# Channel normalisation, overlapping-window attention, and a convolutional feed-forward map

A Trainium2 kernel in raw Bass, and a series of changes to it. Each change is traced through the code, then its result is given.

The kernel runs three stages: `norm_stage` writes normalised pixels `xhat` and their factors `rnorm`, `attention_stage` runs four-head attention over overlapping 16×16 windows, and `map_stage` applies the convolutional part. `attention_stage` walks 38 strips of 19 windows: SP moves strips and key chunks, PE multiplies, the scalar engine takes exponentials and copies `P` out, DVE takes row maxima and adds residuals, and Pool forms `Y` and gathers windows into `ACCO`. `XH` has two slots, chosen by strip parity; a strip is loaded there, updated in place by `residual`, and stored to `x2map` in two column halves. Explicit semaphores order the engines, in `attention_stage` with absolute counts from `n(s, per, off)`, and `hold` is a wait followed by an increment of a progress semaphore.

## The inputs

The reference program's inputs, by name, type and shape:

~~~text
x: float32 [2, 96, 256, 256]
L0_conv_norm1_w: float32 [96]
L0_conv_norm1_b: float32 [96]
L0_conv_wq: float32 [96, 64]
L0_conv_wk: float32 [96, 64]
L0_conv_wv: float32 [96, 96]
L0_conv_wproj: float32 [96, 96]
L0_conv_norm2_w: float32 [96]
L0_conv_norm2_b: float32 [96]
L0_conv_fc1_w: float32 [96, 192]
L0_conv_fc1_b: float32 [192]
L0_conv_dw_w: float32 [192, 1, 5, 5]
L0_conv_dw_b: float32 [192]
L0_conv_fc2_w: float32 [192, 96]
L0_conv_fc2_b: float32 [96]
L0_ffn_W1: float32 [384, 96]
L0_ffn_b1: float32 [384]
L0_ffn_W2: float32 [96, 384]
L0_ffn_b2: float32 [96]
~~~

## The kernel

This version passes the check below. Parts that the changes do not touch are left out, as marked.

~~~python
import concourse.bass as bass
from concourse import mybir
from contextlib import ExitStack
import numpy as np
B, C, H, W = 2, 96, 256, 256
HEADS, DQ, DV = 4, 16, 24
MLP, FFN = 192, 384
PATCH, STEP = 16, 14
NPOS = 19
LAST = NPOS - 1
PULL = LAST * STEP - (H - PATCH)
NSTRIP = B * NPOS
TOK = PATCH * W
PT = PATCH * PATCH
HP = H + 4
NCH = 16
CW = TOK // NCH
fp32, bf16, fp16, fp8 = mybir.dt.float32, mybir.dt.bfloat16, mybir.dt.float16, mybir.dt.float8e5
ALU, ACT, AX = mybir.AluOpType, mybir.ActivationFunctionType, mybir.AxisListType
def hold(eng, passed, signal, count):
    eng.wait_ge(signal, count)
    eng.sem_inc(passed, 1)
def norm_stage(nc, x, ident, stat_sel, bcast_sel, xhat, rnorm, nblk=B * H * W // TOK):
    ctx = ExitStack()
    with ctx:
        def sb(name, shape, dt=fp32):
            return ctx.enter_context(nc.sbuf_tensor(name, shape, dt))
        def sem(name):
            return ctx.enter_context(nc.semaphore(name))
        X = [sb(f"X{i}", [C, TOK]) for i in range(2)]
        XH = [sb(f"XH{i}", [C, TOK]) for i in range(2)]
        SQ = sb("SQ", [C, 4, 2 * CW])
        STD = sb("STD", [C, CW])
        VR = sb("VR", [C, CW])
        RCP = sb("RCP", [C, 2, CW])
        RES = sb("RES", [C, 2, CW])
        PART = sb("PART", [C, CW], bf16)
        RB = sb("RB", [C, CW], bf16)
        EPS = sb("EPS", [C, 2])
        SSEL = sb("SSEL", [C, NCH, C])
        MEANW = sb("MEANW", [C, C])
        BSEL32 = sb("BSEL32", [C, NCH, C])
        BSEL = sb("BSEL", [C, NCH, C], bf16)
        P = ctx.enter_context(nc.psum_tensor("P0", [128, 8, 512], fp32))
# ... lines 45 to 51 left out
        VSTEPS = 7
        BPI = H * W // TOK
# ... lines 54 to 59 left out
        def _(sp):
            for dst, src in ((SSEL[:, :, :], stat_sel), (BSEL32[:, :, :], bcast_sel), (MEANW[:, :], ident[2, 0:C, 0:C])):
                sp.dma_start(dst, src).then_inc(w_loaded, 16)
            sp.sem_inc(stored[1], 16)
            for i in range(2):
                sp.dma_start(X[i][:, :], xv[:, 0, i * TOK:(i + 1) * TOK]).then_inc(x_loaded[i], 16)
            def where(i):
                b = sp.snap(i // BPI)
                return b, nc.s_assert_within(sp.snap(i - b * BPI), 0, BPI - 1, **in_image)
            with sp.Fori(0, nblk // 2 - 1) as k:
                for par in range(2):
# ... lines 71 to 74 left out
                    sp.dma_start(X[par][:, :], xv[:, bass.ds(b2, 1), bass.ds(i2 * TOK, TOK)].rearrange("c a n -> c (a n)"))\
                      .then_inc(x_loaded[par], 16)
                    hold(sp, sp_passed, dve_rn, i + 1)
                    sp.dma_start(rv[:, bass.ds(b0, 1), bass.ds(i0, 1), :].rearrange("c a i n -> c (a i n)"), RCP[0:NCH, 1, :])\
                      .then_inc(r_stored, 16)
                    hold(sp, sp_passed, dve_xh, i * 8 + 8)
                    sp.dma_start(xhat[:, bass.ds(b0, 1), bass.ds(i0 * TOK, TOK)].rearrange("c a n -> c (a n)"), XH[par][:, :])\
                      .then_inc(stored[par], 16)
            for par in range(2):
                i = nblk - 2 + par
# ... lines 85 to 87 left out
                sp.wait_ge(dve_xh, i * 8 + 8)
                sp.dma_start(xhat[:, b, j * TOK:(j + 1) * TOK], XH[par][:, :]).then_inc(stored[par], 16)
            sp.wait_ge(r_stored, 16 * nblk)
            for par in range(2):
                sp.wait_ge(stored[par], 16 * (nblk // 2 + par))
        def pipeline(eng, front, back):
            front(0, 0, None)
# ... lines 95 to 104 left out
        def _(pe):
            T = nc.tensor
            pe.wait_ge(w_loaded, 48)
            pe.wait_ge(dve_init, 1)
            def front(par, i, k):
                pe.wait_ge(x_loaded[par], 16 if k is None else k * 16 + 16)
                def mean(j):
                    T.matmul(P[0:C, j % 4, :], MEANW[:, :], X[par][:, pair(j)], start=True, stop=True).then_inc(pe_mean, 1)
# ... lines 113 to 133 left out
        def _(act):
            A = nc.scalar
            act.wait_ge(dve_init, 1)
            def front(par, i, k):
                for j in range(8):
                    act.wait_ge(dve_cen, i * 8 + (j + 1))
                    if j >= 4:
                        act.wait_ge(pe_var, i * 8 + (j - 3))
                    A.activation(SQ[:, j % 4, :], XH[par][:, pair(j)], ACT.Square).then_inc(act_sq, 1)
                act.wait_ge(pe_var, i * 8 + 8)
                A.activation(STD[:, :], P[0:C, 4 + par, 0:CW], ACT.Sqrt, bias=EPS[:, 0:1]).then_inc(act_std, 1)
# ... lines 145 to 148 left out
        def _(dve):
            V = nc.vector
# ... lines 151 to 154 left out
            def centre(par, i):
                for j in range(8):
                    dve.wait_ge(pe_mean, i * 8 + (j + 1))
                    V.tensor_tensor(XH[par][:, pair(j)], X[par][:, pair(j)], P[0:C, j % 4, :], ALU.subtract).then_inc(dve_cen, 1)
            def chain(par, i):
                v0 = i * VSTEPS
                steps = [0]
                def small(ins):
                    steps[0] += 1
                    ins.then_inc(dve_step, 1)
                    dve.wait_ge(dve_step, v0 + steps[0])
# ... lines 166 to 181 left out
            def back(par, i):
                for j in range(8):
                    dve.wait_ge(pe_bc, i * 8 + (j + 1))
                    V.tensor_tensor(XH[par][:, pair(j)], XH[par][:, pair(j)], P[0:C, 6 + j % 2, :], ALU.mult).then_inc(dve_xh, 1)
            centre(0, 0)
            chain(0, 0)
            with dve.Fori(0, nblk // 2 - 1) as k:
                i = dve.snap(k * 2)
                dve.wait_ge(stored[1], k * 16 + 16)
                centre(1, i + 1)
                back(0, i)
                chain(1, i + 1)
                dve.wait_ge(stored[0], k * 16 + 16)
                centre(0, i + 2)
                back(1, i + 1)
                chain(0, i + 2)
            dve.wait_ge(stored[1], (nblk // 2) * 16)
            centre(1, nblk - 1)
            back(0, nblk - 2)
            chain(1, nblk - 1)
            back(1, nblk - 1)
QK_STEP = {2: 0, 3: 2, 4: 4, 5: 6, 6: 8, 7: 10, 0: 15, 1: 17}
OUT_STEP = {4: 1, 5: 3, 6: 5, 7: 7, 0: 12, 1: 14, 2: 16, 3: 18}
GROUPS = ((0, 5), (5, 10), (10, 15), (15, NPOS))
GROUP_STEP = (6, 11, 16, 1)
NCK = 8
CKC = W // NCK
CK = CKC * PATCH
def attention_stage(nc, xhat, rnorm, n1w, n1b, wq, wk, wv, wproj, ident, share, qrows, sums, x2map, nstrip=NSTRIP):
    ctx = ExitStack()
    with ctx:
        def sb(name, shape, dt=fp32):
            return ctx.enter_context(nc.sbuf_tensor(name, shape, dt))
        def sem(name):
            return ctx.enter_context(nc.semaphore(name))
        XH = sb("XHS", [C, 2, PATCH, W])
        RN = sb("RNS", [C, PATCH, W])
        Y = sb("Y", [C + 1, W, PATCH])
        QS = sb("QS", [128, TOK])
        KS = sb("KS", [128, TOK])
        QB = sb("QB", [128, TOK], bf16)
        KB = sb("KB", [128, TOK], bf16)
        ACCO = sb("ACCO", [128, W, PATCH])
        OS = sb("OS", [128, NPOS, PT])
        RB = sb("RBC", [128, 2, 5, PT])
        RS = sb("RSC", [128, 2, 5 * 8])
        SH = sb("SH", [128, NPOS * 8])
        TOP = sb("TOP", [128, 5 * STEP * STEP])
        TOP0 = sb("TOPA", [128, 2 * STEP])
        EDGE = sb("EDGE", [128, 5 * 2 * PATCH])
        EDGE0 = sb("EDGEA", [128, STEP * PATCH])
        WQKV = sb("WQKV", [C + 1, 2 * 128])
        RAW = sb("RAW", [C, 2 * 128])
        NW = sb("NW", [C, 2])
        WP = sb("WP", [128, C])
        IDN = sb("IDN", [128, 128])
        MSK = sb("MSK", [128, 1])
        QF = sb("QF", [128, PT])
        V = sb("V", [128, 2, 2, 128])
        NM = sb("NM", [128, 2, 128])
        PROB = sb("PROB", [128, 2, 4, 2 * PT])
        P = ctx.enter_context(nc.psum_tensor("P1", [128, 8, 512], fp32))
        B_S, B_ST, B_O, B_MV, B_CK = (0, 1, 2, 0), (3, 4), 5, 6, 7
# ... lines 245 to 254 left out
        W_LOADS = 5 + 3 + HEADS
        PADS = 32
        NWINS = nstrip * NPOS
# ... lines 258 to 265 left out
        def counter(eng, k):
            if k is None:
                return lambda s, per, off: s * per + off
            base = {}
            def count(s, per, off):
                if per not in base:
                    base[per] = eng.snap(k * (2 * per))
                return base[per] + (s * per + off)
            return count
        def strips(eng, body):
            body(0, counter(eng, None), None, False, True)
            with eng.Fori(0, nstrip // 2 - 1) as k:
                n = counter(eng, k)
                body(1, n, k, True, True)
                body(2, n, k, True, True)
            body(nstrip - 1, counter(eng, None), None, True, False)
        block = ctx.enter_context(nc.Block())
        @block.sync
        def _(sp):
            def load(dst, src):
                sp.dma_start(dst, src).then_inc(w_loaded, 16)
            load(NW[:, 0:1], n1w.rearrange("(c a) -> c a", a=1))
            load(NW[:, 1:2], n1b.rearrange("(c a) -> c a", a=1))
            load(IDN[:, :], ident[0, :, :])
            load(MSK[:, :], qrows)
            load(SH[:, :], share[0, :, :])
            sp.wait_ge(dve_init, 1)
            load(heads(RAW, 0)[:, :, 0:DQ], wq.rearrange("c (h d) -> c h d", h=HEADS))
            load(heads(RAW, 0)[:, :, DQ:2 * DQ], wk.rearrange("c (h d) -> c h d", h=HEADS))
            load(heads(RAW, 128)[:, :, 0:DV], wv.rearrange("c (h d) -> c h d", h=HEADS))
            for h in range(HEADS):
                load(WP[32 * h:32 * h + DV, :], wproj[h * DV:(h + 1) * DV, :])
            flat = lambda t: t.rearrange("c r w -> c (r w)")
            x0 = xhat[:, 0, 0:TOK].rearrange("c (r w) -> c r w", w=W)
            for side in range(2):
                half = slice(side * (W // 2), (side + 1) * (W // 2))
                sp.dma_start(XH[:, 0, :, half], x0[:, :, half]).then_inc(x_loaded, 16)
            sp.dma_start(flat(RN[:, :, :]), rnorm[0:1, 0:TOK].to_broadcast([C, TOK])).then_inc(rn_loaded, 16)
            zrow = ACCO[0:C, 0:B * 2 * W // PATCH, :].rearrange("c x r -> c (x r)").rearrange("c (b n) -> c b n", b=B)
            sp.dma_start(x2map[:, :, 0:2 * W], zrow).then_inc(stored, 16)
            sp.dma_start(x2map[:, :, (H + 2) * W:(H + 4) * W], zrow).then_inc(stored, 16)
            x2rows = x2map.rearrange("c b (h w) -> c b h w", w=W)
            def place(s, k):
                if k is None:
                    return s // NPOS, s % NPOS, min(s % NPOS * STEP, H - PATCH)
                u = sp.snap(k * 2 + s)
                b = sp.snap(u // NPOS)
                i = nc.s_assert_within(sp.snap(u - b * NPOS), 0, LAST, **in_image)
                return b, i, nc.s_assert_within(sp.snap(i * STEP - (i // LAST) * PULL), 0, H - PATCH, **in_image)
            def keys(s, n, c):
                hold(sp, sp_passed, act_qs, n(s, NCK, c + 1))
                for h in range(HEADS):
                    sp.dma_start(KS[32 * h:32 * h + DQ, ck(c)], QS[32 * h + DQ:32 * h + 2 * DQ, ck(c)]).then_inc(ks_loaded[c % 4], 16)
            def spread(s, n, q, first):
                j0, j1 = GROUPS[q]
                sl, nw = q % 2, j1 - j0
                hold(sp, sp_passed, act_os, n(s, NPOS, j1))
                for h in range(HEADS):
                    sp.dma_start(RS[32 * h:32 * h + 32, sl, 0:8 * nw],
                                 OS[32 * h + DV:32 * h + DV + 1, j0:j1, :].rearrange("a j t -> a (j t)").rearrange("a (p e) -> a p e", p=32))\
                      .then_inc(sums_in, 16)
                if not first:
                    hold(sp, sp_passed, pool_grp, n(s, 4, q - 1))
                hold(sp, sp_passed, dve_rsh, n(s, 4, q + 1))
                sp.dma_start(sums[sl, 0:HEADS * PT * nw].rearrange("(p e) -> p e", p=128), RS[:, sl, 0:8 * nw]).then_inc(recip_out, 16)
                hold(sp, sp_passed, recip_out, n(s, 64, 16 * q + 16))
                for h in range(HEADS):
                    sp.dma_start(RB[32 * h:32 * h + 32, sl, 0:nw, :].rearrange("p j t -> p (j t)"),
                                 sums[sl:sl + 1, h * PT * nw:(h + 1) * PT * nw].to_broadcast([32, PT * nw])).then_inc(rb_loaded, 16)
            def store(s, k, side):
                b, i, r = place(s, k)
                half = slice(side * (W // 2), (side + 1) * (W // 2))
                src = XH[:, s % 2, :, half]
                if k is None:
                    dst = x2rows[:, b, 2 + r:2 + r + PATCH, half]
                else:
                    dst = x2rows[:, bass.ds(b, 1), bass.ds(nc.s_assert_within(sp.snap(r + 2), 2, H - PATCH + 2, **in_image), PATCH), half]\
                        .rearrange("c a r w -> c (a r) w")
                sp.dma_start(dst, src).then_inc(stored, 16)
            def fetch(s, k, side):
                b, i, r = next_place(s, k)
                half = slice(side * (W // 2), (side + 1) * (W // 2))
                if k is None:
                    src = xhat[:, b, r * W:r * W + TOK].rearrange("c (r w) -> c r w", w=W)
                else:
                    tok = bass.ds(nc.s_assert_within(sp.snap(r * W), 0, (H - PATCH) * W, **in_image), TOK)
                    src = xhat[:, bass.ds(b, 1), tok].rearrange("c a (r w) -> (c a) r w", w=W)
                sp.dma_start(XH[:, (s + 1) % 2, :, half], src[:, :, half]).then_inc(x_loaded, 16)
            def next_place(s, k):
                return place(s + 1, k)
            def body(s, n, k, prev, follow):
                keys(s, n, 2)
                if prev:
                    spread(s - 1, n, 3, False)
                    b, i, r = place(s, k)
                    sp.dma_start(SH[:, :], share[i, :, :] if k is None else share[bass.ds(i, 1), :, :].rearrange("a p e -> (a p) e"))\
                      .then_inc(sh_loaded, 16)
                if follow:
                    b, i, r = next_place(s, k)
                    hold(sp, sp_passed, pool_y, n(s, NCK, NCK))
                    src = rnorm[b:b + 1, r * W:r * W + TOK] if k is None else \
                        rnorm[bass.ds(b, 1), bass.ds(nc.s_assert_within(sp.snap(r * W), 0, (H - PATCH) * W, **in_image), TOK)]
                    sp.dma_start(flat(RN[:, :, :]), src.to_broadcast([C, TOK])).then_inc(rn_loaded, 16)
                keys(s, n, 3)
                keys(s, n, 4)
                spread(s, n, 0, not prev)
                keys(s, n, 5)
                hold(sp, sp_passed, stored, n(s, 32, PADS - 16 if prev else PADS))
                if prev:
                    hold(sp, sp_passed, dve_out, n(s, NCK, 0))
                    store(s - 1, k, 1)
                if follow:
                    fetch(s, k, 0)
                keys(s, n, 6)
                hold(sp, sp_passed, stored, n(s, 32, PADS))
                if follow:
                    fetch(s, k, 1)
                keys(s, n, 7)
                spread(s, n, 1, not prev)
                if follow:
                    keys(s + 1, n, 0)
                spread(s, n, 2, False)
                if follow:
                    keys(s + 1, n, 1)
                hold(sp, sp_passed, dve_out, n(s, NCK, 4))
                store(s, k, 0)
            n0 = counter(sp, None)
            keys(0, n0, 0)
            keys(0, n0, 1)
            strips(sp, body)
            last = nstrip - 1
            spread(last, n0, 3, False)
            sp.wait_ge(dve_out, nstrip * NCK)
            sp.wait_ge(stored, PADS + 32 * last + 16)
            store(last, None, 1)
            sp.wait_ge(stored, PADS + 32 * nstrip)
        @block.gpsimd
        def _(pool):
            G = nc.gpsimd
            def fresh_y(s, n, c, first):
                x = slice(c * CKC, (c + 1) * CKC)
                if c == 0:
                    hold(pool, pool_passed, x_loaded, n(s, 32, 32))
                    hold(pool, pool_passed, rn_loaded, n(s, 16, 16))
                if not first:
                    hold(pool, pool_passed, pe_v, n(s - 1, NPOS, last_win(c) + 1))
                G.tensor_tensor(Y[0:C, x, :], XH[:, s % 2, :, x].rearrange("c r w -> c w r"), RN[:, :, x].rearrange("c r w -> c w r"),
                                ALU.mult).then_inc(pool_y, 1)
            split = lambda t, m: t.rearrange("p (x r) -> p x r", r=m)
            o_all = OS[:, :, :].rearrange("p j (x r) -> p j x r", r=PATCH)
            r_all = [RB[:, i, :, :].rearrange("p j (x r) -> p j x r", r=PATCH) for i in range(2)]
            def group(s, n, q, kind, step, prev):
                j0, j1 = GROUPS[q]
                jm = min(j1, LAST)
                nw = jm - j0
                o, r = o_all, r_all[q % 2]
                hold(pool, pool_passed, rb_loaded, n(s, 256, 64 * q + 64))
                if prev or q > 0:
                    hold(pool, pool_passed, pool_grp, n(s, 4, q))
                if prev:
                    hold(pool, pool_passed, pe_out, n(s - 1, NCK, (3, 5, 7, 8)[q]))
                elif q == 0:
                    pool.wait_ge(stored, PADS)
                x0 = STEP * j0 + 2
                acc = ACCO[:, x0:x0 + STEP * nw, :].rearrange("p (j x) r -> p j x r", x=STEP)
                pieces = [(acc, o[:, j0:jm, 2:PATCH, :], r[:, 0:nw, 2:PATCH, :],
                           lambda m: TOP[:, 0:nw * STEP * m].rearrange("p (j x r) -> p j x r", x=STEP, r=m))]
# ... lines 433 to 444 left out
                def put(ins):
                    done[0] += 1
                    ins.then_inc(pool_step, 1)
                def settle():
                    hold(pool, pool_passed, pool_step, step + done[0])
# ... lines 450 to 470 left out
                return done[0]
            def body(s, n, kind, kind_before, step, prev, follow):
                if prev:
                    step += group(s - 1, n, 3, kind_before, step, s > 1)
                step += group(s, n, 0, kind, step, prev)
                step += group(s, n, 1, kind, step, prev)
                if follow:
                    for c in range(4):
                        fresh_y(s + 1, n, c, False)
                step += group(s, n, 2, kind, step, prev)
                if follow:
                    for c in range(4, NCK):
                        fresh_y(s + 1, n, c, False)
                return step
            KINDS = [0 if i == 0 else 2 if i == LAST else 1 for i in range(NPOS)]
            STEPS_MID = (2 + 6) + (1 + 6) + (1 + 3) + (1 + 3)
# ... lines 487 to 512 left out
        def _(pe):
            T = nc.tensor
# ... lines 515 to 519 left out
            def queries_keys(s, n, c, outs):
                pe.wait_ge(pool_y, n(s, NCK, c + 1))
                if c > 0 or s > 0:
                    pe.wait_ge(act_qs, n(s, NCK, c))
                if outs is not None:
                    pe.wait_ge(dve_out, outs)
                T.matmul(P[:, B_CK, :], WQKV[:, 0:128], yf[:, ck(c)], start=True, stop=True).then_inc(pe_qk, 1)
            def project(s, n, c, kept, outs):
                pe.wait_ge(pool_grp, n(s, 4, c // 2 + 1))
                pe.wait_ge(act_qs, kept)
                if outs is not None:
                    pe.wait_ge(dve_out, outs)
                T.matmul(P[0:C, B_CK, :], WP[:, :], af[:, ck(c)], start=True, stop=True).then_inc(pe_out, 1)
            def values(j):
                for half in range(2):
                    v = T.matmul(P[:, B_MV, PT + half * 128:PT + half * 128 + 128], yf[:, win(j, half * 128, half * 128 + 128)],
                                 WQKV[:, 128:256], start=True, stop=True)
                v.then_inc(pe_v, 1)
            def scores(j, *hs):
                for half in range(2):
                    for h in hs:
                        hr = slice(32 * h, 32 * h + 32)
                        m = T.matmul(P[:, B_S[h], half * PT:(half + 1) * PT],
                                     QB[hr, win(j, half * 128, half * 128 + 128)], KB[hr, win(j)], start=True, stop=True)
                m.then_inc(pe_s, 1)
            def maxima():
                for half in range(2):
                    m = T.transpose(P[:, B_MV, half * 128:half * 128 + 128], NM[:, half, :], IDN[:, :])
                m.then_inc(pe_mt, 1)
            def scores_t(j, pair):
                for half in range(2):
                    for h in (2 * pair, 2 * pair + 1):
                        hr = slice(32 * h, 32 * h + 32)
                        m = T.matmul(P[:, B_ST[h % 2], half * PT:(half + 1) * PT],
                                     KS[hr, win(j, half * 128, half * 128 + 128)], QF[hr, :], start=True, stop=True)
                m.then_inc(pe_st, 1)
            def weigh(par):
                for half in range(2):
                    for h in range(HEADS):
                        m = T.matmul(P[32 * h:32 * h + 32, B_O, 0:PT], V[:, par, half, 32 * h:32 * h + 32],
                                     PROB[:, par, h, half * PT:(half + 1) * PT],
                                     start=(half == 0), stop=(half == 1))
                m.then_inc(pe_pv, 1)
            def body(s, n, k, prev, follow):
                kept, outs = 2, -4
                for j in range(NPOS):
                    par = (s * NPOS + j) % 2
                    more = follow or j < LAST
                    nj = (j + 1) % NPOS
                    pe.wait_ge(dve_max, n(s, 4 * NPOS, 4 * j + 4))
                    pe.wait_ge(act_v, n(s, NPOS, j + 1))
                    maxima()
                    if more:
                        pe.wait_ge(dve_kb, n(s, NCK, NCK * ((j + 1) // NPOS) + first_new(nj) + 1))
                        scores(nj, 0, 1, 2)
                    for c, at in QK_STEP.items():
                        if at == j and (c > 1 or follow):
                            queries_keys(s + (c < 2), n, c, n(s, NCK, outs) if prev or outs > 0 else None)
                            kept += 1
                    for c, at in OUT_STEP.items():
                        if at == j and (c < 4 or prev):
                            project(s - (c > 3), n, c, n(s, NCK, kept), n(s, NCK, outs) if prev or outs > 0 else None)
                            outs += 1
                        elif at == j:
                            outs += 1
                    pe.wait_ge(dve_qf, n(s, NPOS, j + 1))
                    if prev or j > 0:
                        pe.wait_ge(act_exp, n(s, 4 * NPOS, 4 * j))
                    scores_t(j, 0)
                    if more:
                        pe.wait_ge(dve_max, n(s, 4 * NPOS, 4 * j + 5))
                        scores(nj, 3)
                    if prev or j > 0:
                        if prev or j > 1:
                            pe.wait_ge(act_os, n(s, NPOS, j - 1))
                        weigh(1 - par)
                    if more:
                        values(nj)
                    pe.wait_ge(act_exp, n(s, 4 * NPOS, 4 * j + 2))
                    scores_t(j, 1)
            n0 = counter(pe, None)
            queries_keys(0, n0, 0, None)
            queries_keys(0, n0, 1, None)
            pe.wait_ge(dve_kb, 1)
            scores(0, 0, 1, 2)
            values(0)
            pe.wait_ge(dve_max, 1)
            scores(0, 3)
            strips(pe, body)
            last = nstrip - 1
            pe.wait_ge(act_exp, 4 * NWINS)
            pe.wait_ge(act_os, NWINS - 1)
            weigh((NWINS - 1) % 2)
            for c in range(4, NCK):
                project(last, n0, c, nstrip * NCK, last * NCK + c)
        @block.scalar
        def _(act):
            A = nc.scalar
            def keep_qk(s, n, c, first):
                act.wait_ge(pe_qk, n(s, NCK, c + 1))
                if not first:
                    act.wait_ge(dve_qf, n(s - 1, NPOS, last_win(c) + 1))
                A.activation(QS[:, ck(c)], P[:, B_CK, :], ACT.Copy).then_inc(act_qs, 1)
            def keep_v(s, n, j, par):
                act.wait_ge(pe_v, n(s, NPOS, j + 1))
                A.activation(V[:, par, :, :], P[:, B_MV, PT:2 * PT].rearrange("p (a c) -> p a c", a=2), ACT.Copy).then_inc(act_v, 1)
            def keep_o(s, n, j, first):
                act.wait_ge(pe_pv, n(s, NPOS, j + 1))
# ... lines 628 to 630 left out
                A.activation(OS[:, j, :], P[:, B_O, 0:PT], ACT.Copy).then_inc(act_os, 1)
            def body(s, n, k, prev, follow):
                for j in range(NPOS):
                    par = (s * NPOS + j) % 2
                    for c, at in QK_STEP.items():
                        if at == j and (c > 1 or follow):
                            keep_qk(s + (c < 2), n, c, not prev and c > 1)
                    for u in range(4):
                        if u == 2:
                            if prev and j == 0:
                                keep_o(s - 1, n, LAST, k is None and s == 1)
                            elif j > 0:
                                keep_o(s, n, j - 1, not prev)
                            if follow or j < LAST:
                                keep_v(s, n, j + 1, 1 - par)
                        if u % 2 == 0:
                            act.wait_ge(pe_st, n(s, 2 * NPOS, 2 * j + u // 2 + 1))
                        A.activation(PROB[:, par, u, :], P[:, B_ST[u % 2], :], ACT.Exp, scale=DQ ** -0.5).then_inc(act_exp, 1)
            n0 = counter(act, None)
            keep_qk(0, n0, 0, True)
# ... lines 651 to 655 left out
        def _(dve):
            V_ = nc.vector
# ... lines 658 to 669 left out
            def queries16(s, n, c):
                dve.wait_ge(act_qs, n(s, NCK, c + 1))
                V_.tensor_copy(QB[:, ck(c)], QS[:, ck(c)]).then_inc(dve_qb, 1)
            def keys16(s, n, c):
                dve.wait_ge(ks_loaded[c % 4], n(s, 2 * 64, 64 * (c // 4) + 64))
                V_.tensor_scalar(KB[:, ck(c)], KS[:, ck(c)], MSK[:, 0:1], None, ALU.mult).then_inc(dve_kb, 1)
            def query_row(s, n, j):
                dve.wait_ge(pe_mt, n(s, NPOS, j + 1))
                V_.scalar_tensor_tensor(QF[:, :], QS[:, win(j)], MSK[:, 0:1], P[:, B_MV, 0:PT], ALU.mult, ALU.subtract).then_inc(dve_qf, 1)
            def row_max(s, n, j):
                for u in range(4):
                    if u in (0, 3):
                        dve.wait_ge(pe_s, n(s, 2 * NPOS, 2 * j + u // 3 + 1))
                    V_.tensor_reduce(NM[:, :, 32 * u + DQ], P[:, B_S[u], :].rearrange("p (a m) -> p a m", a=2),
                                     axis=AX.X, op=ALU.max).then_inc(dve_max, 1)
            def shares(s, n, q, first):
                j0, j1 = GROUPS[q]
# ... lines 687 to 689 left out
                if q == 0 and not first:
                    dve.wait_ge(sh_loaded, n(s, 16, 0))
                dve.wait_ge(dve_rs, n(s, 4, q + 1))
                V_.tensor_tensor(r, r, SH[:, 8 * j0:8 * j1], ALU.mult).then_inc(dve_rsh, 1)
            def residual(s, n, c):
                dve.wait_ge(pe_out, n(s, NCK, c + 1))
                x = XH[:, s % 2, :, c * CKC:(c + 1) * CKC]
                V_.tensor_tensor(x, P[0:C, B_CK, :].rearrange("c (w r) -> c r w", r=PATCH), x, ALU.add).then_inc(dve_out, 1)
            def body(s, n, k, prev, follow):
                for j in range(NPOS):
                    query_row(s, n, j)
                    if follow or j < LAST:
                        row_max(s, n, j + 1)
                    for c, at in QK_STEP.items():
                        if at == j - 1 and (c > 1 or follow):
                            queries16(s + (c < 2), n, c)
                    for c, at in OUT_STEP.items():
                        if at == j and (c < 4 or prev):
                            residual(s - (c > 3), n, c)
                    for q, at in enumerate(GROUP_STEP):
                        if at == j and (q < 3 or prev):
                            shares(s - (q > 2), n, q, not prev)
                    for c, at in QK_STEP.items():
                        if c == 1 and j == 0:
                            keys16(s, n, 1)
                        elif c != 1 and at == j - 2 and (c > 1 or follow):
                            keys16(s + (c < 2), n, c)
# ... lines 717 to 726 left out
RO, RI = 10, 14
WX, WI = 5, 9
NWIN = 52
WP2 = WX * NWIN + 4
MSTRIP = 26
MPULL = MSTRIP * RO - H
NS2 = B * MSTRIP
KW, MW = RI * WI, RO * WX
TI, TO = RI * WP2, RO * W
FT = 2 * W
NF = TO // FT
XF = 43
NX = (W + XF - 1) // XF
NL = RI * W // FT
NB = (NWIN + 7) // 8
NG = NWIN // 4
GP = 8
NCG = C // (2 * GP)
def map_stage(nc, x, n2w, n2b, fc1w, fc1b, dww, dwb, fc2w, fc2b, w1, b1, w2, b2, ident, stat_sel, bcast_sel, taps, inside,
              x2map, out, nstrip=NS2):
    ctx = ExitStack()
    with ctx:
        def sb(name, shape, dt=fp32):
            return ctx.enter_context(nc.sbuf_tensor(name, shape, dt))
        def sem(name):
            return ctx.enter_context(nc.semaphore(name))
        X2 = sb("X2", [C, RI * W])
        XN = sb("XN", [C + 1, WP2, RI])
        T = sb("T", [C, 3 * TO])
        Y1 = sb("Y1", [128, MLP, NWIN])
        WC = sb("WC", [KW + 1, MLP * MW + 64 - MW])
        Z2 = sb("Z2", [128, C, NWIN])
        Z = sb("Z", [C, 2, WX * NWIN * RO])
        SQ = sb("SQ2", [C, 4, FT])
        STD = sb("STD2", [C, CW])
        STD3 = sb("STD3", [C, CW])
        RCP = sb("RCP2", [C, CW])
        RES = sb("RES2", [C, CW])
        PART = sb("PART2", [C, CW], bf16)
        RB = [sb(f"RB2{i}", [C, CW], bf16) for i in range(2)]
# ... lines 767 to 770 left out
        EPS = sb("EPSB", [C, 1])
        NW = sb("NW2", [C, 3])
        FC1 = sb("FC1", [C + 1, MLP])
        FB = sb("FB", [C + 1, MLP])
# ... lines 775 to 777 left out
        BQ = sb("BQ", [128, 4], fp8)
        BF = sb("BF", [128, 4])
        IDN = sb("IDN2", [128, 128])
        SSEL = sb("SSEL2", [C, NCH - 1 + C])
        MEANW = sb("MEANW2", [C, C])
        BSEL = sb("BSEL2", [C, NCH, C], bf16)
        P = ctx.enter_context(nc.psum_tensor("P2", [128, 8, 512], fp32))
        y1f = Y1[:, :, :].rearrange("p c w -> p (c w)")
        TAPS = y1f[0:26, 0:MW * (KW + 1)].rearrange("t (m k) -> t m k", m=MW)
        DW = y1f[0:26, 6400:6400 + MLP]
# ... lines 788 to 791 left out
        BR = y1f[0:128, 9000:9004]
        xnf = XN[:, :, :].rearrange("c w r -> c (w r)")
        xrow = lambda j: XN[0:C, 2:2 + W, 2 * j:2 * j + 2]
        CN = Z2[0:C, :, :].rearrange("p c w -> p (c w)")[:, 0:TO]
# ... lines 796 to 808 left out
        W_LOADS = 21
        VSTEPS = 5
        NZ = 6
        def zcols(k):
            return k // NZ, k % NZ * 44, min(k % NZ * 44 + 44, WX * NWIN)
        fch = lambda j: slice(j * FT, (j + 1) * FT)
        def tch(half, j):
            return bass.ds(half + j * FT, FT)
        def half_of(eng, u):
            if isinstance(u, int):
                return u % 3 * TO
            return nc.s_assert_within(eng.snap((u - (u // 3) * 3) * TO), 0, 2 * TO, **in_image)
# ... lines 821 to 824 left out
        def _(sp):
            def load(dst, src):
                sp.dma_start(dst, src).then_inc(w_loaded, 16)
            col = lambda v: v.rearrange("(c a) -> c a", a=1)
            row = lambda v: v.rearrange("(a c) -> a c", a=1)
# ... lines 830 to 856 left out
            def top_of(t):
                return t * RO - (t // (MSTRIP - 1)) * MPULL
            def rows_of(u, b):
                return nc.s_assert_within(sp.snap(top_of(nc.s_assert_within(sp.snap(u - b * MSTRIP), 0, MSTRIP - 1, **in_image)) * W),
                                          0, (H - RO) * W, **in_image)
            def fetch_map(u):
                b = sp.snap(u // MSTRIP)
                sp.dma_start(X2[:, :], x2map[:, bass.ds(b, 1), bass.ds(rows_of(u, b), RI * W)]
                             .rearrange("c a n -> c (a n)")).then_inc(x2_loaded, 16)
            def store(u):
                b0 = sp.snap(u // MSTRIP)
                hold(sp, sp_passed, pool_out, sp.snap(u * NF + NF + 2))
                sp.dma_start(ov[:, bass.ds(b0, 1), bass.ds(rows_of(u, b0), TO)].rearrange("c a n -> c (a n)"),
                             T[:, bass.ds(half_of(sp, u), TO)]).then_inc(stored, 16)
            sp.sem_inc(stored, 16)
            sp.wait_ge(dve_xn, NL)
            sp.dma_start(X2[:, :], x2map[:, 0, TO:TO + RI * W]).then_inc(x2_loaded, 16)
            with sp.Fori(0, nstrip - 2) as u:
                bn = sp.snap((u + 1) // MSTRIP)
                m1 = nc.s_assert_within(sp.snap((u + 1) - bn * MSTRIP), 0, MSTRIP - 1, **in_image)
                hold(sp, sp_passed, pe_z1, sp.snap(u * (2 * NZ) + 2 * NZ))
                sp.dma_start(xnf[C:C + 1, :], inside[bass.ds(m1, 1), :]).then_inc(in_loaded, 16)
                hold(sp, sp_passed, dve_xn, sp.snap(u * NL + 2 * NL))
                fetch_map(u + 2)
                bx = sp.snap((u + 2) // MSTRIP)
                hold(sp, sp_passed, stored, sp.snap(u * 16 + 16))
                sp.dma_start(T[:, bass.ds(half_of(sp, u + 2), TO)],
                             xv[:, bass.ds(bx, 1), bass.ds(rows_of(u + 2, bx), TO)].rearrange("c a n -> c (a n)")).then_inc(xo_loaded, 16)
                store(u)
            m1 = (nstrip - 1) % MSTRIP
            sp.wait_ge(pe_z1, (nstrip - 1) * 2 * NZ)
            sp.dma_start(xnf[C:C + 1, :], inside[m1:m1 + 1, :]).then_inc(in_loaded, 16)
            for u in (nstrip - 2, nstrip - 1):
                sp.wait_ge(pool_out, (u + 1) * NF + 2)
                if u > nstrip - 2:
                    sp.wait_ge(stored, u * 16 + 16)
                r = top_of(u % MSTRIP) * W
                sp.dma_start(ov[:, u // MSTRIP, r:r + TO], T[:, u % 3 * TO:u % 3 * TO + TO]).then_inc(stored, 16)
            sp.wait_ge(stored, nstrip * 16 + 16)
        @block.gpsimd
        def _(pool):
            G = nc.gpsimd
            def begin(u):
                n = u * 16 + 16 if isinstance(u, int) else pool.snap(u * 16 + 16)
                pool.wait_ge(xo_loaded, n)
                pool.wait_ge(x2_loaded, n)
                t = T[:, bass.ds(half_of(pool, u), TO)].rearrange("c (r w) -> c r w", w=W)
                G.tensor_tensor(t, t, X2[:, 2 * W:2 * W + TO].rearrange("c (r w) -> c r w", w=W), ALU.add).then_inc(pool_x, 1)
            def end(u):
                o0 = u * NF if isinstance(u, int) else pool.snap(u * NF)
                half = half_of(pool, u)
                for j in range(NF):
                    pool.wait_ge(dve_y, o0 + (j + 1))
                    G.tensor_tensor(T[:, tch(half, j)], T[:, tch(half, j)], Y16[:, j % 2, :], ALU.add).then_inc(pool_out, 1)
            pool.sem_inc(pool_out, 2)
# ... lines 912 to 917 left out
        def _(pe):
            M = nc.tensor
# ... lines 920 to 998 left out
                def beside(piece, *js):
                    if v is not None:
                        for j in js:
                            piece(v, j)
# ... lines 1003 to 1052 left out
                def beside(piece, *js):
                    if v is not None:
                        for j in js:
                            piece(v, j)
# ... lines 1057 to 1107 left out
        def _(act):
            A = nc.scalar
            act.wait_ge(dve_w, 1)
            def square2(v, j):
                act.wait_ge(dve_cen, v * NL + (j + 1))
                if j >= 2:
                    act.wait_ge(pe_var, v * NL + (j - 1))
                A.activation(SQ[:, 2 + j % 2, :], X2[:, fch(j)], ACT.Square).then_inc(act_sq, 1)
            def std2(v):
                act.wait_ge(pe_var, v * NL + NL)
                A.activation(STD[:, :], P[0:C, 7, 0:CW], ACT.Sqrt, bias=EPS[:, 0:1]).then_inc(act_std, 1)
            def square3(n5, j):
                act.wait_ge(dve_cen3, n5 + (j + 1))
                if j >= 2:
                    act.wait_ge(pe_var3, n5 + (j - 1))
                A.activation(SQ[:, j % 2, :], CN[:, fch(j)], ACT.Square).then_inc(act_sq3, 1)
# ... lines 1124 to 1128 left out
            def out16(n5, j):
                act.wait_ge(pe_y, n5 + (j + 1))
                act.wait_ge(pool_out, n5 + max(2, j + 1))
                A.activation(Y16[:, j % 2, :], P[0:C, 3, :], ACT.Copy).then_inc(act_y, 1)
# ... lines 1133 to 1137 left out
            def first_half(n12, n6, v):
                for k in range(2 * NZ):
                    act.wait_ge(pe_z1, n12 + (k + 1))
                    half, x0, x1 = zcols(k)
                    A.activation(Z[:, half, x0 * RO:x1 * RO], P[0:C, 6 + k % 2, 0:(x1 - x0) * RO], ACT.Gelu).then_inc(act_z1, 1)
                for q in range(NCG):
                    act.wait_ge(pe_conv, n6 + (q + 1))
# ... lines 1145 to 1153 left out
                def beside(*rs):
                    if v is not None:
                        windows(v, *rs)
# ... lines 1157 to 1192 left out
        def _(dve):
            V = nc.vector
# ... lines 1195 to 1205 left out
            V.tensor_copy(W2Q[:, :, :], W2R, saturate=False)
            V.tensor_copy(BQ[:, :], BR, saturate=False).then_inc(dve_step, 1)
            dve.wait_ge(dve_step, 1)
            V.tensor_copy(BF[:, :], BQ[:, :])
# ... lines 1210 to 1237 left out
            def scale2(v, j):
                dve.wait_ge(pe_bc, v * NL + (j + 1))
                V.tensor_tensor(xrow(j), X2[:, fch(j)].rearrange("c (r w) -> c w r", w=W),
                                P[0:C, 5 + j % 2, :].rearrange("c (r w) -> c w r", w=W), ALU.mult).then_inc(dve_xn, 1)
# ... lines 1242 to 1247 left out
            def centre3(half3, n5, j):
                dve.wait_ge(pe_mean3, n5 + (j + 1))
                V.tensor_tensor(CN[:, fch(j)], T[:, tch(half3, j)], P[0:C, 2 + j % 2, :], ALU.subtract).then_inc(dve_cen3, 1)
            def scale3(n5, j):
                hold(dve, dve_passed, pe_bc3, n5 + (j + 1))
                if j >= 2:
                    hold(dve, dve_passed, pe_h, n5 + (j - 1))
                V.tensor_tensor(T8[:, j % 2, :], CN[:, fch(j)], P[0:C, 4, :], ALU.mult, saturate=False).then_inc(dve_t8, 1)
            def hidden8(n5, j):
                if j >= 1:
# ... lines 1258 to 1265 left out
                if j >= 1:
                    hold(dve, dve_passed, pe_y, n5 + j)
                V.tensor_scalar(H8[:, :, :], H16[:, :, :], 0.0, None, ALU.max, saturate=False).then_inc(dve_h8, 1)
            def out16(n5, j):
                dve.wait_ge(act_y, n5 + (j + 1))
                V.tensor_scalar(Y16[:, j % 2, :], Y16[:, j % 2, :], BF[0:C, 3:4], None, ALU.add).then_inc(dve_y, 1)
# ... lines 1272 to 1290 left out
                def beside(piece, *js):
                    if v is not None:
                        for j in js:
                            piece(v, j)
# ... lines 1295 to 1332 left out
def constants():
# ... lines 1334 to 1350 left out
    share = np.stack([np.concatenate([np.tile(np.concatenate(row[a:b]).reshape(32, -1), (HEADS, 1)) for a, b in GROUPS], 1)
# ... lines 1352 to 1366 left out
def kernel(**inputs):
# ... lines 1368 to 1373 left out
    t = {n: nc.dram_tensor(n, a.shape, fp32, kind="ExternalInput").ap() for n, a in arrays.items()}
# ... lines 1375 to 1377 left out
    xhat = nc.dram_tensor("xhat", (C, B, H * W), fp32, kind="Internal").ap()
    rnorm = nc.dram_tensor("rnorm", (B, H * W), fp32, kind="Internal").ap()
    sums = nc.dram_tensor("sums", (2, HEADS * 5 * PT), fp32, kind="Internal").ap()
    x2map = nc.dram_tensor("x2map", (C, B, HP * W), fp32, kind="Internal").ap()
    out = nc.dram_tensor("out", (B, C, H, W), fp32, kind="ExternalOutput").ap()
# ... lines 1383 to 1391 left out
~~~

## The check

Each version is built for the chip and then run in the instruction-level simulator with its race detector on. The run must end, and the outputs must be finite and agree with the reference within bounds. A version can fail by a data race (a PSUM bank conflict among them), a semaphore race, a deadlock, NaN or inf, wrong values, a read of memory that it has not written, or a refusal by the build. The simulator fills memory that was never written with NaN and refuses most reads of bytes that still belong to an earlier tile.

## Change 1, to the kernel above

~~~diff
--- before.py
+++ after.py
@@ -370,7 +370,6 @@
                 keys(s, n, 4)
                 spread(s, n, 0, not prev)
                 keys(s, n, 5)
-                hold(sp, sp_passed, stored, n(s, 32, PADS - 16 if prev else PADS))
                 if prev:
                     hold(sp, sp_passed, dve_out, n(s, NCK, 0))
                     store(s - 1, k, 1)
~~~

The change removes SP's wait on `stored` that stood in `body` before `store(s - 1, k, 1)` and `fetch(s, k, 0)`. Two things are to be checked: whether `store(s - 1, k, 0)` has finished reading its half of `XH` before `fetch(s, k, 0)` writes that half, and whether the remaining waits on `stored` are exact with both half stores of a strip in flight together.

`fetch(s, k, 0)` writes half 0 of slot `(s + 1) % 2`, which `store(s - 1, k, 0)` read; in strip 0 no store has yet read that slot. SP issued that store at the end of the preceding `body`, and then, in `spread(s, n, 0, not prev)`, issued the `recip_out` DMA and held until `recip_out` reached `n(s, 64, 16)`, the total issued so far. The store's outer dimension is 96 and the `recip_out` DMA's is 128, so both use all 16 DMA engines. The Trainium skill, page "DMA: Bandwidth & Descriptors", states that each engine's semaphore increment lands only after every earlier write from that engine. The passed hold therefore proves the store complete, its reads included.

At `hold(sp, sp_passed, stored, n(s, 32, PADS))` SP has issued two pad DMAs, `s` stores of side 0 and `s` of side 1: 32 + 32s, exactly the awaited count. The closing waits, `PADS + 32 * last + 16` and `PADS + 32 * nstrip`, equal the totals too. The two half stores of a strip write disjoint columns of `x2map`.

Verdict: it passes the check.

Result: the version passed the check.

## Change 2, on top of change 1

~~~diff
--- before.py
+++ after.py
@@ -296,10 +296,7 @@
             for h in range(HEADS):
                 load(WP[32 * h:32 * h + DV, :], wproj[h * DV:(h + 1) * DV, :])
             flat = lambda t: t.rearrange("c r w -> c (r w)")
-            x0 = xhat[:, 0, 0:TOK].rearrange("c (r w) -> c r w", w=W)
-            for side in range(2):
-                half = slice(side * (W // 2), (side + 1) * (W // 2))
-                sp.dma_start(XH[:, 0, :, half], x0[:, :, half]).then_inc(x_loaded, 16)
+            sp.dma_start(flat(XH[:, 0, :, :]), xhat[:, 0, 0:TOK]).then_inc(x_loaded, 16)
             sp.dma_start(flat(RN[:, :, :]), rnorm[0:1, 0:TOK].to_broadcast([C, TOK])).then_inc(rn_loaded, 16)
             zrow = ACCO[0:C, 0:B * 2 * W // PATCH, :].rearrange("c x r -> c (x r)").rearrange("c (b n) -> c b n", b=B)
             sp.dma_start(x2map[:, :, 0:2 * W], zrow).then_inc(stored, 16)
@@ -342,30 +339,25 @@
                     dst = x2rows[:, bass.ds(b, 1), bass.ds(nc.s_assert_within(sp.snap(r + 2), 2, H - PATCH + 2, **in_image), PATCH), half]\
                         .rearrange("c a r w -> c (a r) w")
                 sp.dma_start(dst, src).then_inc(stored, 16)
-            def fetch(s, k, side):
-                b, i, r = next_place(s, k)
-                half = slice(side * (W // 2), (side + 1) * (W // 2))
-                if k is None:
-                    src = xhat[:, b, r * W:r * W + TOK].rearrange("c (r w) -> c r w", w=W)
-                else:
-                    tok = bass.ds(nc.s_assert_within(sp.snap(r * W), 0, (H - PATCH) * W, **in_image), TOK)
-                    src = xhat[:, bass.ds(b, 1), tok].rearrange("c a (r w) -> (c a) r w", w=W)
-                sp.dma_start(XH[:, (s + 1) % 2, :, half], src[:, :, half]).then_inc(x_loaded, 16)
+            def rows(t, b, r):
+                if isinstance(r, int):
+                    return t[:, b, r * W:r * W + TOK]
+                return t[:, bass.ds(b, 1), bass.ds(nc.s_assert_within(sp.snap(r * W), 0, (H - PATCH) * W, **in_image), TOK)].rearrange("c a n -> c (a n)")
             def next_place(s, k):
                 return place(s + 1, k)
             def body(s, n, k, prev, follow):
                 keys(s, n, 2)
-                if prev:
-                    spread(s - 1, n, 3, False)
-                    b, i, r = place(s, k)
-                    sp.dma_start(SH[:, :], share[i, :, :] if k is None else share[bass.ds(i, 1), :, :].rearrange("a p e -> (a p) e"))\
-                      .then_inc(sh_loaded, 16)
                 if follow:
                     b, i, r = next_place(s, k)
                     hold(sp, sp_passed, pool_y, n(s, NCK, NCK))
                     src = rnorm[b:b + 1, r * W:r * W + TOK] if k is None else \
                         rnorm[bass.ds(b, 1), bass.ds(nc.s_assert_within(sp.snap(r * W), 0, (H - PATCH) * W, **in_image), TOK)]
                     sp.dma_start(flat(RN[:, :, :]), src.to_broadcast([C, TOK])).then_inc(rn_loaded, 16)
+                if prev:
+                    spread(s - 1, n, 3, False)
+                    b, i, r = place(s, k)
+                    sp.dma_start(SH[:, :], share[i, :, :] if k is None else share[bass.ds(i, 1), :, :].rearrange("a p e -> (a p) e"))\
+                      .then_inc(sh_loaded, 16)
                 keys(s, n, 3)
                 keys(s, n, 4)
                 spread(s, n, 0, not prev)
@@ -373,13 +365,14 @@
                 if prev:
                     hold(sp, sp_passed, dve_out, n(s, NCK, 0))
                     store(s - 1, k, 1)
+                keys(s, n, 6)
+                keys(s, n, 7)
                 if follow:
-                    fetch(s, k, 0)
-                keys(s, n, 6)
-                hold(sp, sp_passed, stored, n(s, 32, PADS))
-                if follow:
-                    fetch(s, k, 1)
-                keys(s, n, 7)
+                    b, i, r = next_place(s, k)
+                    hold(sp, sp_passed, stored, n(s, 32, PADS))
+                    sp.dma_start(flat(XH[:, (s + 1) % 2, :, :]), rows(xhat, b, r)).then_inc(x_loaded, 16)
+                else:
+                    hold(sp, sp_passed, stored, n(s, 32, PADS))
                 spread(s, n, 1, not prev)
                 if follow:
                     keys(s + 1, n, 0)
@@ -404,7 +397,7 @@
             def fresh_y(s, n, c, first):
                 x = slice(c * CKC, (c + 1) * CKC)
                 if c == 0:
-                    hold(pool, pool_passed, x_loaded, n(s, 32, 32))
+                    hold(pool, pool_passed, x_loaded, n(s, 16, 16))
                     hold(pool, pool_passed, rn_loaded, n(s, 16, 16))
                 if not first:
                     hold(pool, pool_passed, pe_v, n(s - 1, NPOS, last_win(c) + 1))
~~~

The change loads each strip into `XH` with one DMA, for all strips but the first after `keys(s, n, 7)`, counts `x_loaded` by 16, and moves the `RN` load before `spread(s - 1, n, 3, False)`. Two things are to be checked: whether SP's new order of waits, `pool_y` included, forms no cycle with other engines, and whether the `stored` wait covers both half stores of strip `s - 1` before `XH` is overwritten.

`keys(s, n, 2)` waits for chunk 2 of strip `s`, which PE computes in window 0 of strip `s`; PE has by then issued every `values` call of strip `s - 1`. The `pool_y` wait that follows needs `fresh_y` of strip `s`. In Pool's order those calls stand before `group(s - 1, n, 3, ...)`, so they need nothing from the `spread` now behind the wait. Ahead of them, group 2 of strip `s - 1` takes `rb_loaded` from a `spread` of the preceding `body`, and `pe_out` from projections in PE windows 1, 3 and 5 of strip `s - 1`. The strip's `x_loaded` and `rn_loaded` DMAs were issued in that `body` as well, so no circle closes. One load per strip gives `16 * (s + 1)`, which is `n(s, 16, 16)`.

The load overwrites slot `(s + 1) % 2`, that of strip `s - 1`. Before it SP has issued two pads and `s` stores of each side, 32 + 32s, and `n(s, 32, PADS)` asks for all of them. `store(s - 1, k, 1)` itself followed the `dve_out` hold, so the residual adds into that slot are finished.

Verdict: it passes the check.

Result: the version passed the check.

## Change 3, on top of change 2

~~~diff
--- before.py
+++ after.py
@@ -362,6 +362,7 @@
                 keys(s, n, 4)
                 spread(s, n, 0, not prev)
                 keys(s, n, 5)
+                hold(sp, sp_passed, stored, n(s, 32, PADS - 16 if prev else PADS))
                 if prev:
                     hold(sp, sp_passed, dve_out, n(s, NCK, 0))
                     store(s - 1, k, 1)
~~~

The change adds a wait on `stored` in SP's `body`, after `keys(s, n, 5)` and before `store(s - 1, k, 1)`. Two things are to be checked: whether stores issued earlier can bring `stored` to the awaited count in every strip, the first included, and whether the later wait at `n(s, 32, PADS)` still covers both half stores before the whole-strip load into `XH`.

The two pad DMAs give `stored` 32 before the strip loop starts. In strip 0 `prev` is false, so the added hold asks for `PADS`, which is 32. In a later strip it asks for `32 * s + PADS - 16`. By then SP has issued the pads, `store(·, k, 0)` for strips 0 to `s - 1`, and `store(·, k, 1)` for strips 0 to `s - 2`: 32 + 16s + 16(s - 1), the same number. In strip 1 that is 48, the pads and one half store. `store(s - 1, k, 1)`, which stands behind the hold, is not counted in it. The stores are already issued and their `dve_out` waits passed, so nothing that SP has still to do is needed for them to land.

`store(s - 1, k, 1)` then brings the issued total to 32 + 32s. The later hold, after `keys(s, n, 7)`, still asks for `n(s, 32, PADS)`, the same 32 + 32s, so every store of both sides through strip `s - 1` must have landed before the whole-strip load overwrites slot `(s + 1) % 2`.

Verdict: it passes the check.

Result: the version passed the check.

## Change 4, to the kernel above

~~~diff
--- before.py
+++ after.py
@@ -595,16 +595,15 @@
                         weigh(1 - par)
                     if more:
                         values(nj)
-                    pe.wait_ge(act_exp, n(s, 4 * NPOS, 4 * j + 2))
-                    scores_t(j, 1)
             n0 = counter(pe, None)
             queries_keys(0, n0, 0, None)
             queries_keys(0, n0, 1, None)
             pe.wait_ge(dve_kb, 1)
-            scores(0, 0, 1, 2)
+            scores(0, 0)
+            scores(0, 1)
+            pe.wait_ge(dve_max, 2)
+            scores(0, 2, 3)
             values(0)
-            pe.wait_ge(dve_max, 1)
-            scores(0, 3)
             strips(pe, body)
             last = nstrip - 1
             pe.wait_ge(act_exp, 4 * NWINS)
~~~

The change removes the `act_exp` wait and `scores_t(j, 1)` from PE's window loop and issues the first window's scores in three calls, with a `dve_max` wait before the last. Two things are to be checked: whether `pe_st` still reaches every count for which the scalar engine's `body` waits, and whether each `pe_s` count awaited in `row_max` implies that the `P` banks it reads are written.

With `scores_t(j, 1)` gone, PE raises `pe_st` once per window. In window 0 the scalar engine waits for 1 at `u` 0 and for 2 at `u` 2, stopping there with `act_exp` at 2. PE's second increment lies in window 1 behind its `act_exp` wait for `4 * j`, which is 4. Each waits for the other, so the strip loop cannot proceed. That circle lies inside the loop, and a fault before the loop is met first.

PE's `maxima()` in window 0 waits for `dve_max` of 4, so the four reductions of window 0 run ahead of it. In `row_max`, `u` 0 waits for `pe_s` of 1, and `u` 1 has no wait of its own. That count now comes from `scores(0, 0)`, which writes only bank `B_S[0]`, bank 0. DVE goes on to read bank 1 on all partitions while `scores(0, 1)`, whose increment is the second, can still be writing it. The Trainium skill, page "PSUM — Partial Sum Buffer", makes two engines on one bank and quadrant a collision error with wrong data for the reader.

Verdict: it fails with a data race.

Result: the version failed with a data race.

~~~text
PsumBankConflict: PSUM bank conflict (core 0): DVE READ(P1) and the earlier PE WRITE(P1) both use PSUM bank 1, partitions 0-31, and nothing orders them: the earlier instruction is PE instruction #1287 and engine DVE is only synchronized with PE instructions through #1285. Two engines may not access one 2048-byte PSUM bank within the same 32-partition quadrant at the same time, reads included and whether or not their bytes overlap (here partitions 0-127 on PE and 0-127 on DVE): the bank is one single-ported RAM per partition and the hardware does not arbitrate. On trn2 the NEFF runs to completion and NRT reports TRAINIUM_NC_ERROR_TYPE_PSUM_COLLISION (NRT_EXEC_COMPLETED_WITH_ERR, code 1004), a colliding read can return corrupted data and a colliding Activation or DVE write is mostly dropped; measured for every pairing of a PE write, an Activation read or write and a DVE read or write in one block, clean across quadrants and across banks. Order the two with a semaphore wait, or put them on different banks. (neuron-cc's scheduler fences such pairs, in a pass concourse does not run; Tile serializes the accesses to each PSUM bank.)
[cut]
~~~
